# A change to a kernel

A Trainium2 kernel in raw Bass. Each change is traced through the code before it is run; then its result is given, and at the end why.

## The inputs

From the reference program:

~~~python
kernel_name = 'mk_xattn_ffn_d4_seqx_r8_74d624'
~~~

The reference program's inputs, by name, type and shape:

~~~text
x: float32 [64, 128, 128]
ctx_1024: float32 [64, 120, 128]
mask_BxS2_bf0: bool [64, 120]
mask_1x1xSxS2_ik0: int32 [1, 1, 128, 120]
L0_xattn_Wq: float32 [128, 128]
L0_xattn_bq: float32 [128]
L0_xattn_Wk: float32 [128, 128]
L0_xattn_bk: float32 [128]
L0_xattn_Wv: float32 [128, 128]
L0_xattn_bv: float32 [128]
L0_xattn_Wo: float32 [128, 128]
L0_xattn_bo: float32 [128]
L0_ffn_prototypes: float32 [32, 128]
L0_ffn_B: float32 [32, 16, 128]
L0_ffn_A: float32 [32, 128, 16]
L0_ffn_bias: float32 [32, 128]
L0_ffn_temp: float32 []
L1_xattn_wq: float32 [128, 128]
L1_xattn_bq: float32 [128]
L1_xattn_wk: float32 [128, 128]
L1_xattn_bk: float32 [128]
L1_xattn_wv: float32 [128, 128]
L1_xattn_bv: float32 [128]
L1_xattn_wo: float32 [128, 128]
L1_xattn_bo: float32 [128]
L1_ffn_shared_up: float32 [2, 64, 128]
L1_ffn_shared_down: float32 [2, 128, 64]
L1_ffn_routed_up: float32 [16, 64, 128]
L1_ffn_routed_down: float32 [16, 128, 64]
L1_ffn_router_w: float32 [16, 128]
L2_xattn_W_q: float32 [128, 128]
L2_xattn_b_q: float32 [128]
L2_xattn_W_k: float32 [128, 128]
L2_xattn_b_k: float32 [128]
L2_xattn_W_v: float32 [128, 128]
L2_xattn_b_v: float32 [128]
L2_xattn_W_o: float32 [128, 128]
L2_xattn_b_o: float32 [128]
L2_ffn_wg: float32 [128, 8]
L2_ffn_w1: float32 [8, 128, 512]
L2_ffn_b1: float32 [8, 512]
L2_ffn_w2: float32 [8, 512, 128]
L2_ffn_b2: float32 [8, 128]
L3_xattn_Wq: float32 [128, 128]
L3_xattn_Wk: float32 [128, 128]
L3_xattn_Wv: float32 [128, 128]
L3_xattn_Wo: float32 [128, 128]
L3_ffn_ln1_scale: float32 [128]
L3_ffn_ln1_shift: float32 [128]
L3_ffn_wq: float32 [128, 128]
L3_ffn_wk: float32 [128, 128]
L3_ffn_wv: float32 [128, 128]
L3_ffn_wo: float32 [128, 128]
L3_ffn_bo: float32 [128]
L3_ffn_ln2_scale: float32 [128]
L3_ffn_ln2_shift: float32 [128]
L3_ffn_gate_w: float32 [128, 8]
L3_ffn_w1: float32 [8, 128, 256]
L3_ffn_w2: float32 [8, 128, 256]
L3_ffn_w3: float32 [8, 256, 128]
~~~

## The kernel

This version passes the check below. Parts that the changes do not touch are left out, as marked.

~~~python
from contextlib import ExitStack
import concourse.bass as bass
import numpy as np
from concourse import mybir
F32 = mybir.dt.float32
BF16 = mybir.dt.bfloat16
F32R = mybir.dt.float32r
U8 = mybir.dt.uint8
I32 = mybir.dt.int32
ALU = mybir.AluOpType
ACT = mybir.ActivationFunctionType
AX = mybir.AxisListType
P = 128
D = 128
NB = 64
GB = 4
NG = NB // GB
GT = GB * P
NH = 16
HD = D // NH
KC = 120
STRIDE = 4
KCLS = KC // STRIDE
PARTS = 8
# ... lines 25 to 30 stand in the diff
    eng.wait_ge(sem, value)
class Namespace:
    pass
def allocator(nc, stack):
    numbers = []
    def zero_semaphores():
        numbers.sort()
        runs = []
        for n in numbers:
            if runs and runs[-1].stop == n:
                runs[-1] = range(runs[-1].start, n + 1)
            else:
                runs.append(range(n, n + 1))
        for run in runs:
            nc.gpsimd.sem_clear(run)
        nc.all_engine_barrier()
    stack.callback(zero_semaphores)
    def sb(name, shape, dt=F32):
        return stack.enter_context(nc.sbuf_tensor(name, shape, dt))
    def ps(name, shape, dt=F32):
        return stack.enter_context(nc.psum_tensor(name, shape, dt))
    def sem(name):
        handle = stack.enter_context(nc.semaphore(name))
        numbers.append(handle.num)
        return handle
    return sb, ps, sem
# ... lines 57 to 63 left out
def pairs_loop(eng, end, body):
    body(0)
    with eng.Fori(2, end - 1, 2) as g:
        body(g)
class Norm:
    def __init__(self, nc, R, sb, sem, name):
        self.nc, self.R = nc, R
        self.mean = sb(name + "_mean", [P, NB])
        self.rstd = sb(name + "_rstd", [P, NB])
        self.work = sb(name + "_work", [P, 4, NB])
        self.steps = sem(name + "_norm_steps")
        self.var_ready = sem(name + "_var_ready")
        self.std_ready = sem(name + "_std_ready")
    def vector(self, dve):
# ... lines 78 to 81 left out
        v.tensor_tensor(w[:, 1, :], s[:, :, 1], s[:, :, 4], ALU.subtract).then_inc(self.steps, 1)
        v.tensor_tensor(w[:, 2, :], s[:, :, 2], s[:, :, 5], ALU.add).then_inc(self.steps, 1)
        dve.wait_ge(self.steps, 3)
        v.tensor_scalar(self.mean[:], w[:, 0, :], 0.5, None, ALU.mult).then_inc(self.steps, 1)
        v.tensor_tensor(w[:, 3, :], w[:, 1, :], w[:, 1, :], ALU.mult).then_inc(self.steps, 1)
        dve.wait_ge(self.steps, 5)
        v.scalar_tensor_tensor(w[:, 0, :], w[:, 3, :], D / 4.0, w[:, 2, :], ALU.mult, ALU.add).then_inc(self.steps, 1)
        dve.wait_ge(self.steps, 6)
        v.tensor_scalar(w[:, 1, :], w[:, 0, :], 1.0 / D, EPS, ALU.mult, ALU.add).then_inc(self.var_ready, 1)
# ... lines 91 to 96 left out
    def apply(self, dve, g, h):
        for j in range(GB):
            b = g * GB + j
            last = self.nc.vector.tensor_scalar(h[:, j, :], self.R.x[:, b, :],
                                                self.mean[:, bass.ds(b, 1)], self.rstd[:, bass.ds(b, 1)],
                                                ALU.subtract, ALU.mult)
        return last
# ... lines 104 to 107 left out
def residual(nc, R, dve, sem, g, out, done):
    xg = R.x[:, bass.ds(g * GB, GB), :]
    nc.vector.tensor_tensor(xg, xg, out, ALU.add).then_inc(sem, 1)
    dve.wait_ge(sem, done)
    for j in range(GB):
        b = g * GB + j
        nc.vector.bn_stats(R.stats[:, b, :], R.x[:, b, :]).then_inc(R.stats_done, 1)
def load_phase(nc, R, I):
    with ExitStack() as stack:
# ... lines 117 to 122 stand in the diff
                for i in range(4):
                    q = slice(i * NB // 4, (i + 1) * NB // 4)
                    sp.dma_start(R.x[:, q, :], I["x"][:, q, :]).then_inc(x_in[i], 16)
# ... lines 126 to 133 stand in the diff
                    if b % (NB // 4) == 0:
                        dve.wait_ge(x_in[b // (NB // 4)], 16)
                    nc.vector.bn_stats(R.stats[:, b, :], R.x[:, b, :]).then_inc(R.stats_done, 1)
def renorm_phase(nc, R, out):
    view = out.rearrange("b t d -> t b d")
    with ExitStack() as stack:
        sb, ps, sem = allocator(nc, stack)
        norm = Norm(nc, R, sb, sem, "renorm")
        shift = sb("renorm_shift", [P, NB])
        y_ready, shift_ready = sem("y_ready"), sem("shift_ready")
        kept = [sem(f"kept{i}") for i in range(PARTS)]
        with nc.Block() as block:
            @block.sync
            def _(sp):
                for i in range(PARTS):
                    q = slice(i * NB // PARTS, (i + 1) * NB // PARTS)
                    sp.dma_start(view[:, q, :], R.x[:, q, :]).then_inc(kept[i], 16)
                for i in range(PARTS):
                    sp.wait_ge(kept[i], 16)
            @block.scalar
            def _(act):
                norm.scalar(act)
                act.wait_ge(shift_ready, 1)
                for i in range(PARTS):
                    act.wait_ge(kept[i], 16)
                    for b in range(i * NB // PARTS, (i + 1) * NB // PARTS):
                        nc.scalar.activation(R.x[:, b, :], R.x[:, b, :], ACT.Identity, scale=norm.rstd[:, b:b + 1],
                                             bias=shift[:, b:b + 1]).then_inc(y_ready, 1)
            @block.vector
            def _(dve):
                norm.vector(dve)
                nc.vector.scalar_tensor_tensor(shift[:], norm.mean[:], -1.0, norm.rstd[:], ALU.mult,
                                               ALU.mult).then_inc(shift_ready, 1)
                for b in range(NB):
                    dve.wait_ge(y_ready, b + 1)
                    nc.vector.bn_stats(R.stats[:, b, :], R.x[:, b, :]).then_inc(R.stats_done, 1)
def attention_phase(nc, R, I, name, wq, wk, wv, wo, bq=None, bk=None, bv=None, bo=None, hepos=False,
                    own_keys=False, mask=None, causal=None, pad=None, ln=None):
    packed = not hepos
    TR = 3 * 32
# ... lines 174 to 179 left out
    W = 4 * KN
    steps_of = ["ht", "k", "q", "v"] if own_keys else ["k", "ht", "q", "v"]
    slot_of = dict(zip(steps_of, (0, 1, 2, 3) if U == 1 else (0, 4, 8 if mask is not None else 7, 13) if not own_keys else (1, 4, 8, 13)))
    with ExitStack() as stack:
        sb, ps, sem = allocator(nc, stack)
        n_ = lambda s: f"{name}_{s}"
        norm = Norm(nc, R, sb, sem, name)
# ... lines 187 to 193 left out
        H = sb(n_("h"), [P, GB, D])
# ... lines 195 to 203 left out
        slots = sb(n_("slots"), [TR, 4] if packed else [P, 4, STRIDE])
# ... lines 205 to 237 left out
        h_ready, h_used = sem(n_("h_ready")), sem(n_("h_used"))
# ... lines 239 to 248 left out
        rd_ready, ct_ready, o_done, x_added = (sem(n_(s)) for s in ("rd_ready", "ct_ready", "o_done", "x_added"))
# ... lines 250 to 273 left out
        with nc.Block() as block:
# ... lines 275 to 327 left out
                    def pair(g):
                        ctx_load(g + 2, 0)
                        ctx_load(g + 3, 1)
# ... lines 331 to 333 left out
                def pair(g):
                    ctx_load(g + 2, 0)
                    stack_terms(g + 1, 1)
                    ctx_load(g + 3, 1)
                    stack_terms(g + 2, 0)
# ... lines 339 to 604 left out
            def _(pe):
# ... lines 606 to 633 left out
                def scores(g, s, par):
# ... lines 635 to 648 left out
                    if pad is not None:
                        b = g * GB + j
                        rows = padb[0:1, b, :].unsqueeze(1).to_broadcast([1, 4, KC])
# ... lines 652 to 726 left out
def ctx_count(g, par):
    return (g + 2 - par) * 8
# ... lines 729 to 737 stand in the diff
    m, eq, r = scratch
    bc = lambda a: a.unsqueeze(2).to_broadcast([P, NB, E])
    for it in range(k):
        link(v.tensor_reduce(m[:], cur, AX.X, ALU.max))
        link(v.tensor_tensor(eq[:], cur, bc(m[:]), ALU.is_equal))
        link(v.tensor_tensor(eq[:], eq[:], rank[:].unsqueeze(1).to_broadcast([P, NB, E]), ALU.mult))
        link(v.tensor_reduce(r[:], eq[:], AX.X, ALU.max))
        one = each[it] if each is not None else eq[:]
# ... lines 746 to 752 left out
def routing_part(nc, R, I, name, X, kind, wr, loads, extra, splits=()):
    E = X.E
    TOP = {"proto": 2, "shared": 4, "capacity": 2, "swiglu": 2}[kind]
    with ExitStack() as stack:
        sb, ps, sem = allocator(nc, stack)
        n_ = lambda s: f"{name}r_{s}"
# ... lines 759 to 765 stand in the diff
        ex = sb(n_("ex"), [P, NB, E])
        dist = sb(n_("dist"), [P, NB, E])
        TR = [ps(n_(f"tr{i}"), [P, 512]) for i in range(2)]
        LG = [ps(n_(f"lg{i}"), [P, GB, E]) for i in range(2)]
        small_in, big_in = sem(n_("small_in")), sem(n_("big_in"))
        raw = [sb(n_(f"raw{i}"), hi.shape) for i, (_, hi, _) in enumerate(splits)]
        raw_in = [sem(n_(f"raw_in{i}")) for i in range(len(splits))]
        high_ready, low_ready = sem(n_("high_ready")), sem(n_("low_ready"))
        h_ready, tr_ready, hs_ready, lg_ready, l_ready = (sem(n_(s)) for s in
                                                         ("h_ready", "tr_ready", "hs_ready", "lg_ready", "l_ready"))
        ht_in, chain, act_step, pe_step = [sem(n_(f"ht_in{i}")) for i in range(2)], sem(n_("chain")), sem(n_("act_step")), sem(n_("pe_step"))
        act_go, pe_go, scans, x2_ready = (sem(n_(s)) for s in ("act_go", "pe_go", "scans", "x2_ready"))
        if kind == "proto":
# ... lines 779 to 783 left out
            PQ = ps(n_("pq"), [P, E])
        if kind == "swiglu":
            lnc = sb(n_("lnc"), [P, 2])
        if kind == "capacity":
# ... lines 788 to 793 stand in the diff
            CUM = [ps(n_(f"cum{i}"), [P, NB * E]) for i in range(2)]
            TOT = [ps(n_("tot0"), [P, NB * E]), ps(n_("tot1"), [P, NB * E])]
        n_small = 2 + {"proto": 1, "shared": 0, "capacity": 1, "swiglu": 2}[kind]
        with nc.Block() as block:
            @block.sync
            def _(sp):
                sp.dma_start(WR[:], wr).then_inc(small_in, 16)
                sp.dma_start(rank[:], extra["rank"].to_broadcast([P, E])).then_inc(small_in, 16)
                if kind == "proto":
                    sp.dma_start(temp[:, 0:1], extra["temp"].to_broadcast([P, 1])).then_inc(small_in, 16)
                if kind == "swiglu":
                    for c in range(2):
                        sp.dma_start(lnc[:, c:c + 1], extra["ln"][c].rearrange("(p a) -> p a", a=1)).then_inc(small_in, 16)
                if kind == "capacity":
                    sp.dma_start(tri[:], I["tri"]).then_inc(small_in, 16)
                for i, (w, hi, lo) in enumerate(splits):
# ... lines 810 to 815 stand in the diff
                def pair(g):
                    keep(g, 0)
                    keep(g + 1, 1)
                pairs_loop(sp, NG, pair)
                for i in range(2):
                    sp.wait_ge(ht_in[i], 8 * NG)
                sp.wait_ge(big_in, 16 * len(loads))
            @block.gpsimd
            def _(pool):
                for i, (w, hi, lo) in enumerate(splits):
                    pool.wait_ge(high_ready, i + 1)
                    nc.gpsimd.tensor_tensor(lo[:], raw[i][:], hi[:].bitcast(F32), ALU.subtract).then_inc(low_ready, 1)
            @block.tensor
            def _(pe):
# ... lines 830 to 833 left out
                    t.matmul(PQ[:], R.ones[:], protoT2[:], start=True, stop=True).then_inc(pe_step, 1)
                def turn(g, par):
# ... lines 836 to 842 stand in the diff
                    at_least(pe, l_ready, g - 1)
                    for j in range(GB):
# ... lines 845 to 847 left out
                def pair(g):
                    turn(g + 1, 1)
# ... lines 850 to 856 stand in the diff
                if kind == "capacity":
                    for i in range(2):
# ... lines 859 to 862 left out
            @block.scalar
            def _(act):
                a = nc.scalar
                norm.scalar(act)
# ... lines 867 to 873 stand in the diff
                    else:
                        ins = a.activation(HS[par][:], TR[par][:], ACT.Copy)
                    ins.then_inc(hs_ready, 1)
                def lg(g, par):
                    act.wait_ge(lg_ready, g + 1)
                    a.activation(X.logits[:, bass.ds(g * GB, GB), :], LG[par][:], ACT.Copy).then_inc(l_ready, 1)
                hs(0, 0)
                def pair(g):
                    hs(g + 1, 1)
                    lg(g, 0)
                    hs(g + 2, 0)
                    lg(g + 1, 1)
# ... lines 886 to 898 left out
            def _(dve):
                v = nc.vector
                count = [0]
                def link(ins):
                    count[0] += 1
                    ins.then_inc(chain, 1)
                    dve.wait_ge(chain, count[0])
                norm.vector(dve)
                dve.wait_ge(small_in, 16 * n_small)
                if kind == "proto":
                    link(v.tensor_tensor(protoT2[:], WR[:], WR[:], ALU.mult))
                    dve.wait_ge(pe_step, 1)
                    link(v.tensor_copy(psq[:], PQ[:]))
                    link(v.tensor_scalar(temp[:, 1:2], temp[:, 0:1], -1.0, None, ALU.mult))
                    link(v.tensor_tensor(temp[:, 0:1], temp[:, 0:1], temp[:, 1:2], ALU.max))
                    link(v.tensor_scalar(temp[:, 0:1], temp[:, 0:1], 0.1, None, ALU.max))
# ... lines 915 to 920 stand in the diff
                        dve.wait_ge(h_ready, g + 1)
                        at_least(dve, x2_ready, (g - 1) * GB)
                        for j in range(GB):
                            b = g * GB + j
                            v.scalar_tensor_tensor(junk[:, par, j, :], H[par][:, j, :], 1.0, H[par][:, j, :], ALU.mult, ALU.mult,
                                                   accum_out=x2[:, bass.ds(b, 1)]).then_inc(x2_ready, 1)
                def pair(g):
                    ln_group(g, 0)
                    ln_group(g + 1, 1)
# ... lines 930 to 933 left out
                for i, (w, hi, lo) in enumerate(splits):
                    dve.wait_ge(raw_in[i], 16)
                    v.tensor_copy(hi[:], raw[i][:]).then_inc(high_ready, 1)
# ... lines 937 to 940 left out
                dve.wait_ge(l_ready, NG)
# ... lines 942 to 944 left out
                if kind == "proto":
# ... lines 946 to 957 left out
                    v.tensor_tensor(ex[:], dist[:], bc(m[:]), ALU.subtract).then_inc(act_go, 1)
                    dve.wait_ge(act_step, 2)
                else:
                    link(v.tensor_reduce(m[:], L[:], AX.X, ALU.max))
                    v.tensor_tensor(ex[:], L[:], bc(m[:]), ALU.subtract).then_inc(act_go, 1)
# ... lines 963 to 966 left out
                G = X.gates[:]
                if kind == "shared":
                    link(v.tensor_reduce(m[:], ex[:], AX.X, ALU.add))
                    link(v.tensor_tensor(G, G, ex[:], ALU.mult))
                else:
                    link(v.tensor_tensor(G, G, ex[:], ALU.mult))
                    link(v.tensor_reduce(m[:], G, AX.X, ALU.add))
                link(v.reciprocal(r[:], m[:]))
# ... lines 975 to 980 stand in the diff
                        dve.wait_ge(pe_step, i + 1)
                        link(v.tensor_copy(total[i][:], TOT[i][:].rearrange("p (b e) -> p b e", e=E)))
                        for e in range(E):
                            ins = v.tensor_tensor_scan(run[i][:, :, e], ones64[:], total[i][:, :, e], 0.0, ALU.mult,
# ... lines 985 to 991 left out
                        link(v.tensor_tensor(total[i][:], CUM[i][:].rearrange("p (b e) -> p b e", e=E), total[i][:],
                                             ALU.add))
                        if i == 1:
                            link(v.tensor_tensor(total[1][:], total[1][:],
# ... lines 996 to 1003 stand in the diff
    if before_lo is not None:
        before_lo()
    return t.matmul(out, w_hi, a_lo, start=False, stop=stop)
def gated_rows_phase(nc, R, I, name, kind):
    E = 32 if kind == "proto" else 16
    BL = 4 if kind == "proto" else 9
    UNG = 0 if kind == "proto" else 1
    AR = 4 if kind == "proto" else 6
    TERMS = 96 // E
    K3 = TERMS * E
    LAG = 2 if kind == "proto" else 3
    COPY_UNIT, SUM_UNIT, ADD_UNIT = (2, 3, 3) if kind == "proto" else (3, 4, 5)
    with ExitStack() as stack:
        sb, ps, sem = allocator(nc, stack)
        n_ = lambda s: f"{name}_{s}"
        X = Experts(nc, R, sb, sem, name, E)
        HI = {w: sb(n_(w + "hi"), [P, BL * P], F32R) for w in ("up", "down")}
        LO = {w: sb(n_(w + "lo"), [P, BL * P], F32R) for w in ("up", "down")}
        SEL = sb(n_("sel"), [K3, BL - UNG, P], BF16)
        loads = [(SEL[:], I[n_("sel")])]
        if kind == "proto":
            BI = sb(n_("bias"), [K3, D])
            BI3 = [sb(n_(f"bias{i}"), [K3, D], BF16) for i in range(3)]
            loads += [(BI[E * i:E * (i + 1), :], I[n_("bias")]) for i in range(TERMS)]
        extra = {"rank": I[f"rank{E}"], "temp": I["temp"] if kind == "proto" else None}
        splits = [(I[n_(w)], HI[w], LO[w]) for w in ("up", "down")]
# ... lines 1030 to 1034 left out
        XH = [sb(n_(f"xh{i}"), [P, GT], F32R) for i in range(2)]
        XL = [sb(n_(f"xl{i}"), [P, GT], F32R) for i in range(2)]
        A = [sb(n_(f"a{i}"), [P, GT]) for i in range(2)]
        AG = [sb(n_(f"ag{i}"), [P, GT]) for i in range(2)]
        AH = [sb(n_(f"ah{i}"), [P, GT], F32R) for i in range(AR)]
        AL = [sb(n_(f"al{i}"), [P, GT], F32R) for i in range(AR)]
        YS = [sb(n_(f"ys{i}"), [P, GT]) for i in range(2)]
        PU = [ps(n_(f"pu{i}"), [P, 512]) for i in range(2)]
        PG = [ps(n_(f"pg{i}"), [P, 512]) for i in range(2)]
        PO = [ps(n_(f"po{i}"), [P, GT]) for i in range(2)]
        PT3 = ps(n_("pt3"), [K3, GT], BF16)
        PX = ps(n_("px"), [P, GB, D])
        names = ("split", "gs_ready", "gt_psum", "gt_ready", "xh_ready", "xl_ready", "up_ready", "ge_ready", "a_ready",
                 "ag_ready", "hi_ready", "lo_ready", "dn_ready", "ys_ready", "px_ready", "x_added", "zeroed", "bias_split")
        Z = {s: sem(n_(s)) for s in names}
# ... lines 1050 to 1056 left out
        with nc.Block() as block:
            @block.gpsimd
            def _(pool):
                pool.wait_ge(Z["split"], 5)
                if TERMS > 3:
                    pool.wait_ge(Z["zeroed"], 1)
                def stage(g, par):
                    at_least(pool, Z["gt_psum"], g - 1)
                    src = g3[:, bass.ds(g * GB, GB), :, :].rearrange("p b t e -> p b (t e)")
                    nc.gpsimd.tensor_copy(GS[par][:], src).then_inc(Z["gs_ready"], 1)
                def pair(g):
                    stage(g, 0)
                    stage(g + 1, 1)
                pairs_loop(pool, NG, pair)
            @block.vector
            def _(dve):
# ... lines 1073 to 1076 left out
                    v.tensor_copy(XH[par][:], src).then_inc(Z["xh_ready"], 1)
                    dve.wait_ge(Z["xh_ready"], g + 1)
                    v.tensor_tensor(XL[par][:], src, XH[par][:].bitcast(F32), ALU.subtract).then_inc(Z["xl_ready"], 1)
# ... lines 1080 to 1108 left out
                def low(g, c, par):
                    n = g * BL + c
                    q = par * BL + c
                    dve.wait_ge(Z["hi_ready"], n + 1)
                    at_least(dve, Z["dn_ready"], n - AR + 1)
                    v.tensor_tensor(AL[q % AR][:], AG[q % 2][:], AH[q % AR][:].bitcast(F32),
                                    ALU.subtract).then_inc(Z["lo_ready"], 1)
# ... lines 1116 to 1137 left out
                def rows(g, c, par):
                    n = g * BL + c
                    q = par * BL + c
                    act.wait_ge(Z["up_ready"], n + 1)
                    at_least(act, Z["ag_ready"], n - 1)
                    a.activation(A[q % 2][:], PU[q % 2][:], func).then_inc(Z["a_ready"], 1)
                def high(g, c, par):
                    n = g * BL + c
                    q = par * BL + c
                    act.wait_ge(Z["ag_ready"], n + 1)
                    at_least(act, Z["dn_ready"], n - AR + 1)
                    a.activation(AH[q % AR][:], AG[q % 2][:], ACT.Copy).then_inc(Z["hi_ready"], 1)
                def sums(g, par):
                    act.wait_ge(Z["dn_ready"], (g + 1) * BL)
                    at_least(act, Z["px_ready"], g - 1)
                    a.activation(YS[par][:], PO[par][:], ACT.Copy).then_inc(Z["ys_ready"], 1)
# ... lines 1154 to 1204 left out
                def sums_turn(g, par):
                    pe.wait_ge(Z["ys_ready"], g + 1)
                    at_least(pe, Z["x_added"], g)
                    for j in range(GB):
                        last = t.transpose(PX[:, j, :], YS[par][:, j * P:(j + 1) * P], R.ident[:])
                    last.then_inc(Z["px_ready"], 1)
# ... lines 1211 to 1226 left out
def gated_outputs_phase(nc, R, I, name, kind, out=None):
    E = 8
    HB = 4 if kind == "capacity" else 2
    N = E * HB
    two = kind == "swiglu"
    LAG = 3 if two else 2
# ... lines 1233 to 1235 left out
    with ExitStack() as stack:
        sb, ps, sem = allocator(nc, stack)
        n_ = lambda s: f"{name}_{s}"
        X = Experts(nc, R, sb, sem, name, E)
        pieces = [("w1", N * P), ("wd", N * D)] + ([("w2", N * P)] if two else [])
        HI = {w: sb(n_(w + "hi"), [P, cols], F32R) for w, cols in pieces}
        LO = {w: sb(n_(w + "lo"), [P, cols], F32R) for w, cols in pieces}
        SEL = sb(n_("sel"), [K3, E, P], BF16)
        loads = [(SEL[:], I[n_("sel")])]
        if not two:
            B1, B2 = sb(n_("b1"), [P, N]), sb(n_("b2"), [P, E])
            loads += [(B1[:], I[n_("b1")]), (B2[:], I[n_("b2")])]
        extra = {"rank": I["rank8"], "cap": 2 * NB * P // E, "ln": (I["ln2_scale"], I["ln2_shift"]) if two else None}
        splits = [(I[n_(w)], HI[w], LO[w]) for w, _ in pieces]
# ... lines 1250 to 1254 left out
        XH = [sb(n_(f"xh{i}"), [P, GT], F32R) for i in range(2)]
        XL = [sb(n_(f"xl{i}"), [P, GT], F32R) for i in range(2)]
        A = [sb(n_(f"a{i}"), [P, GT]) for i in range(2)]
        AH = [sb(n_(f"ah{i}"), [P, GT], F32R) for i in range(4)]
        AL = [sb(n_(f"al{i}"), [P, GT], F32R) for i in range(4)]
        S = [sb(n_(f"s{i}"), [P, GT]) for i in range(2)] if two else None
        YG = [sb(n_(f"yg{i}"), [P, GT]) for i in range(2)]
        YA = [sb(n_(f"ya{i}"), [P, GT]) for i in range(2)]
        GX = [sb(n_(f"gx{i}"), [P, GT]) for i in range(2)]
        PU = [ps(n_(f"pu{i}"), [P, 512]) for i in range(2)]
        PV = [ps(n_(f"pv{i}"), [P, 512]) for i in range(2)] if two else None
        PY = [ps(n_(f"py{i}"), [P, GT]) for i in range(2)]
        PG = ps(n_("pg"), [P, GT])
        PT = ps(n_("pt"), [P, GB, D])
        Z = {s: sem(n_(s)) for s in ("split", "zeroed", "gs_ready", "gt_psum", "gt_ready", "xh_ready", "xl_ready",
                                     "up_ready", "s_ready", "a_ready", "hi_ready", "lo_ready", "dn_ready", "ge_ready",
                                     "gx_ready", "yg_ready", "ya_ready", "px_ready", "x_added", "presummed")}
# ... lines 1272 to 1280 left out
        with nc.Block() as block:
# ... lines 1282 to 1284 left out
                    def load(g, par):
                        sp.dma_start(KEPT[par][:], view[:, bass.ds(g * GB, GB), :]).then_inc(kept_in[par], 16)
# ... lines 1287 to 1293 left out
                    def pair(g):
                        turn_over(g, 0)
                        turn_over(g + 1, 1)
# ... lines 1297 to 1304 left out
            def _(pool):
# ... lines 1306 to 1310 left out
                def group(g, par, first, last):
                    if not last:
                        stage(g + 1, 1 - par)
                    for e in range(1, E):
                        pool.wait_ge(Z["yg_ready"], g * E + e + 1)
                        if e == 1:
                            at_least(pool, Z["px_ready"], g - 1)
                            ins = v.tensor_tensor(YA[par][:], YG[0][:], YG[1][:], ALU.add)
                        else:
                            pool.wait_ge(Z["ya_ready"], g * ADDS + e - 1)
                            ins = v.tensor_tensor(YA[par][:], YA[par][:], YG[e % 2][:], ALU.add)
# ... lines 1322 to 1329 left out
            def _(dve):
# ... lines 1331 to 1334 left out
                    v.tensor_copy(XH[par][:], src).then_inc(Z["xh_ready"], 1)
                    dve.wait_ge(Z["xh_ready"], g + 1)
                    v.tensor_tensor(XL[par][:], src, XH[par][:].bitcast(F32), ALU.subtract).then_inc(Z["xl_ready"], 1)
# ... lines 1338 to 1342 left out
                    v.tensor_tensor(A[s % 2][:], S[s % 2][:], PV[s % 2][:], ALU.mult).then_inc(Z["a_ready"], 1)
                def high(g, s):
                    n = g * N + s
                    dve.wait_ge(Z["a_ready"], n + 1)
                    at_least(dve, Z["dn_ready"], n - 3)
                    v.tensor_copy(AH[s % 4][:], A[s % 2][:]).then_inc(Z["hi_ready"], 1)
                def low(g, s):
                    n = g * N + s
                    dve.wait_ge(Z["hi_ready"], n + 1)
                    at_least(dve, Z["dn_ready"], n - 3)
                    v.tensor_tensor(AL[s % 4][:], A[s % 2][:], AH[s % 4][:].bitcast(F32),
                                    ALU.subtract).then_inc(Z["lo_ready"], 1)
                def weigh(g, u):
# ... lines 1356 to 1361 left out
                    if two:
                        ins = v.tensor_tensor(YG[e % 2][:], PY[e % 2][:], GX[e % 2][:], ALU.mult)
                    else:
                        ins = v.scalar_tensor_tensor(YG[e % 2][:], PY[e % 2][:], B2[:, e:e + 1], GX[e % 2][:], ALU.add, ALU.mult)
# ... lines 1366 to 1395 left out
                        v.tensor_tensor(KEPT[par][:], KEPT[par][:], PT[:], ALU.add).then_inc(Z["x_added"], 1)
# ... lines 1397 to 1412 left out
                def rows(g, s):
                    n = g * N + s
                    act.wait_ge(Z["up_ready"], n + 1)
                    if two:
                        at_least(act, Z["a_ready"], n - 1)
                        a.activation(S[s % 2][:], PU[s % 2][:], ACT.Silu).then_inc(Z["s_ready"], 1)
                    else:
                        at_least(act, Z["lo_ready"], n - 1)
                        a.activation(A[s % 2][:], PU[s % 2][:], ACT.Gelu, bias=B1[:, s:s + 1]).then_inc(Z["a_ready"], 1)
                def high(g, s):
                    n = g * N + s
                    act.wait_ge(Z["a_ready"], n + 1)
                    at_least(act, Z["dn_ready"], n - 3)
                    a.activation(AH[s % 4][:], A[s % 2][:], ACT.Copy).then_inc(Z["hi_ready"], 1)
# ... lines 1427 to 1454 left out
            def _(pe):
                t = nc.tensor
                def up(g, s, par):
                    n = g * N + s
                    at_least(pe, Z["a_ready"], n - 1)
                    if s == 0:
                        pe.wait_ge(Z["xh_ready"], g + 1)
                        pe.wait_ge(Z["xl_ready"], g + 1)
                    w = slice(s * P, (s + 1) * P)
                    last = three_passes(t, PU[s % 2][:], HI["w1"][:, w], LO["w1"][:, w], XH[par][:], XL[par][:])
                    if two:
                        last = three_passes(t, PV[s % 2][:], HI["w2"][:, w], LO["w2"][:, w], XH[par][:], XL[par][:])
                    last.then_inc(Z["up_ready"], 1)
                def down(g, s, par):
# ... lines 1469 to 1471 left out
                    pe.wait_ge(Z["hi_ready"], n + 1)
# ... lines 1473 to 1477 left out
                    three_passes(t, PY[e % 2][:], HI["wd"][:, w], LO["wd"][:, w], AH[s % 4][:], AL[s % 4][:],
                                 start=(c == 0), stop=(c == HB - 1),
                                 before_lo=lambda: pe.wait_ge(Z["lo_ready"], n + 1)).then_inc(Z["dn_ready"], 1)
# ... lines 1481 to 1486 left out
                def sums_turn(g, par, turned):
                    pe.wait_ge(Z["ya_ready"], (g + 1) * ADDS)
                    pe.wait_ge(Z["gt_ready"], turned)
                    for j in range(GB):
                        last = t.transpose(PT[:, j, :], YA[par][:, j * P:(j + 1) * P], R.ident[:])
                    last.then_inc(Z["px_ready"], 1)
                def group(g, par, first, last):
# ... lines 1494 to 1503 left out
                    if last:
                        for u in range(N - LAG, N):
                            down(g, u, par)
# ... lines 1507 to 1512 stand in the diff
        R = Namespace()
        R.x = sb("x", [P, NB, D])
        R.stats = sb("stats", [P, NB, 6])
        R.ident = sb("ident", [P, P])
        R.ident_bf = sb("ident_bf", [P, P], BF16)
# ... lines 1518 to 1523 stand in the diff
        gated_rows_phase(nc, R, I, "f0", "proto")
        attention_phase(nc, R, I, "a1", I["L1_xattn_wq"], I["L1_xattn_wk"], I["L1_xattn_wv"], I["L1_xattn_wo"],
                        I["L1_xattn_bq"], I["L1_xattn_bk"], I["L1_xattn_bv"], I["L1_xattn_bo"])
# ... lines 1527 to 1533 stand in the diff
        attention_phase(nc, R, I, "s3", I["L3_ffn_wq"], I["L3_ffn_wk"], I["L3_ffn_wv"], I["L3_ffn_wo"],
                        bo=I["L3_ffn_bo"], own_keys=True, causal=I["causal_own"],
                        ln=(I["L3_ffn_ln1_scale"], I["L3_ffn_ln1_shift"]))
        gated_outputs_phase(nc, R, I, "f3", "swiglu", out)
def laid_out(inputs):
# ... lines 1539 to 1572 left out
    up = np.concatenate([a["L1_ffn_shared_up"], a["L1_ffn_routed_up"]])
    down = np.concatenate([a["L1_ffn_shared_down"], a["L1_ffn_routed_down"]])
# ... lines 1575 to 1586 left out
    place = np.arange(P)
# ... lines 1588 to 1599 left out
    for n, e, blocks_, rows in (("f0", 32, 4, 16), ("f1", 16, 8, 64), ("f2", 8, 8, P), ("f3", 8, 8, P)):
# ... lines 1601 to 1605 left out
def kernel(**inputs):
# ... lines 1607 to 1609 left out
    arrays, I = {}, {}
    for name, a in laid_out(inputs).items():
        arrays["in_" + name] = a
        I[name] = nc.dram_tensor("in_" + name, a.shape, mybir.dt.from_np(a.dtype), kind="ExternalInput").ap()
# ... lines 1614 to 1617 left out
~~~

## The check

Each version is built for the chip and then run in the instruction-level simulator with its race detector on. The run must end, and the outputs must be finite and agree with the reference within bounds. A version can fail by a data race, a semaphore race, a deadlock, NaN or inf, wrong values, a read of memory that it has not written, or a refusal by the build. The simulator fills memory that was never written with NaN and refuses most reads of bytes that still belong to an earlier tile.

## Change 1, to the kernel above

~~~diff
--- before.py
+++ after.py
@@ -25,6 +25,8 @@
 EPS = 1e-5
 SCALE = float(HD) ** -0.5
 FAR = -1.0e30
+E2 = 8
+CAP = 2 * NB * P // E2
 def at_least(eng, sem, value):
     if isinstance(value, int) and value <= 0:
         return
@@ -117,6 +119,7 @@
         sb, ps, sem = allocator(nc, stack)
         x_in = [sem(f"load_x{i}") for i in range(4)]
         const_in = sem("load_const")
+        zero, zeros = sb("load_zero", [P, D]), sem("load_zeros")
         with nc.Block() as block:
             @block.sync
             def _(sp):
@@ -126,8 +129,14 @@
                 sp.dma_start(R.ident[:], I["ident"]).then_inc(const_in, 16)
                 sp.dma_start(R.ident_bf[:], I["ident_bf"]).then_inc(const_in, 16)
                 sp.wait_ge(const_in, 32)
+                sp.wait_ge(zeros, 1)
+                view = R.dispatched[0:E2 * CAP, :].rearrange("(i p r) d -> i p r d", p=P, r=16)
+                for i in range(E2 * CAP // (16 * P)):
+                    sp.dma_start(view[i], zero[:].unsqueeze(1).to_broadcast([P, 16, D])).then_inc(R.dispatch_zeroed, 16)
+                sp.wait_ge(R.dispatch_zeroed, 16 * (E2 * CAP // (16 * P)))
             @block.vector
             def _(dve):
+                nc.vector.memset(zero[:], 0.0).then_inc(zeros, 1)
                 nc.vector.memset(R.ones[:], 1.0)
                 nc.vector.memset(R.ones_bf[:], 1.0)
                 for b in range(NB):
@@ -729,9 +738,16 @@
 def v_broadcast(v):
     return v.rearrange("(a p) -> a p", a=1).to_broadcast([P, D])
 class Experts:
-    def __init__(self, nc, R, sb, sem, name, E):
+    def __init__(self, nc, R, sb, sem, name, E, by_rows=False):
         self.E = E
-        self.ht = sb(name + "_htall", [P, NB * P])
+        self.by_rows = by_rows
+        if by_rows:
+            self.rows = sb(name + "_rows", [P, NB, D])
+            self.slots = sb(name + "_slots", [P, 2, NB])
+            self.kept = sb(name + "_kept", [P, 2, NB])
+            self.weight = sb(name + "_weight", [P, 2, NB])
+        else:
+            self.ht = sb(name + "_htall", [P, NB * P])
         self.logits = sb(name + "_logits", [P, NB, E])
         self.gates = sb(name + "_gates", [P, NB, E])
 def top_choices(nc, v, link, X, cur, scratch, rank, E, k, chosen, each=None):
@@ -759,7 +775,7 @@
         norm = Norm(nc, R, sb, sem, n_("n"))
         WR = sb(n_("wr"), [P, E])
         rank = sb(n_("rank"), [P, E])
-        H = [sb(n_(f"h{i}"), [P, GB, D]) for i in range(2)]
+        H = None if X.by_rows else [sb(n_(f"h{i}"), [P, GB, D]) for i in range(2)]
         HS = [sb(n_(f"hs{i}"), [P, GT]) for i in range(2)]
         m, r = sb(n_("m"), [P, NB]), sb(n_("r"), [P, NB])
         eq = sb(n_("eq"), [P, NB, E])
@@ -788,6 +804,7 @@
             one = [sb(n_(f"one{i}"), [P, NB, E]) for i in range(2)]
             oneb = [sb(n_(f"oneb{i}"), [P, NB, E], BF16) for i in range(2)]
             tri = sb(n_("tri"), [P, P], BF16)
+            first = sb(n_("first"), [P, E])
             total = [sb(n_(f"total{i}"), [P, NB, E]) for i in range(2)]
             run = [sb(n_(f"run{i}"), [P, NB, E]) for i in range(2)]
             ones64 = sb(n_("ones64"), [P, NB])
@@ -810,6 +827,9 @@
                     sp.dma_start(raw[i][:], w).then_inc(raw_in[i], 16)
                 for t, w in loads:
                     sp.dma_start(t, w).then_inc(big_in, 16)
+                if X.by_rows:
+                    sp.wait_ge(big_in, 16 * len(loads))
+                    return
                 def keep(g, par):
                     sp.wait_ge(hs_ready, g + 1)
                     sp.dma_start(X.ht[:, bass.ds(g * GT, GT)], HS[par][:]).then_inc(ht_in[par], 16)
@@ -836,7 +856,8 @@
                     pe.wait_ge(h_ready, g + 1)
                     at_least(pe, hs_ready, g - 1)
                     for j in range(GB):
-                        last = t.transpose(TR[par][:, j * P:(j + 1) * P], H[par][:, j, :], R.ident[:])
+                        h = X.rows[:, g * GB + j, :] if X.by_rows else H[par][:, j, :]
+                        last = t.transpose(TR[par][:, j * P:(j + 1) * P], h, R.ident[:])
                     last.then_inc(tr_ready, 1)
                 def scores(g, par):
                     pe.wait_ge(hs_ready, g + 1)
@@ -850,7 +871,11 @@
                     scores(g, 0)
                     turn(g + 2, 0)
                     scores(g + 1, 1)
-                pairs_loop(pe, NG - 2, pair)
+                if X.by_rows:
+                    for g in range(0, NG - 2, 2):
+                        pair(g)
+                else:
+                    pairs_loop(pe, NG - 2, pair)
                 turn(NG - 1, 1)
                 scores(NG - 2, 0)
                 scores(NG - 1, 1)
@@ -867,7 +892,8 @@
                 act.wait_ge(small_in, 16 * n_small)
                 def hs(g, par):
                     act.wait_ge(tr_ready, g + 1)
-                    at_least(act, ht_in[par], (g - par) * 8)
+                    if not X.by_rows:
+                        at_least(act, ht_in[par], (g - par) * 8)
                     at_least(act, lg_ready, g - 1)
                     if kind == "swiglu":
                         ins = a.activation(HS[par][:], TR[par][:], ACT.Identity, scale=lnc[:, 0:1], bias=lnc[:, 1:2])
@@ -915,6 +941,9 @@
                     link(v.reciprocal(temp[:, 1:2], temp[:, 0:1]))
                     link(v.tensor_scalar(temp[:, 1:2], temp[:, 1:2], -1.0, None, ALU.mult))
                 def ln_group(g, par):
+                    if X.by_rows:
+                        norm.apply(dve, g, X.rows[:, bass.ds(g * GB, GB), :]).then_inc(h_ready, 1)
+                        return
                     at_least(dve, tr_ready, g - 1)
                     norm.apply(dve, g, H[par]).then_inc(h_ready, 1)
                     if kind == "proto":
@@ -975,6 +1004,8 @@
                 link(v.tensor_tensor(G, G, bc(r[:]), ALU.mult))
                 if kind == "capacity":
                     link(v.memset(ones64[:], 1.0))
+                    link(v.tensor_scalar(first[:], rank[:], -float(extra["cap"]), float(E * extra["cap"] - 1), ALU.mult,
+                                         ALU.add))
                     for i in range(2):
                         v.tensor_copy(oneb[i][:], one[i][:]).then_inc(pe_go, 1)
                     for i in range(2):
@@ -996,8 +1027,13 @@
                                                  run[0][:, NB - 1, :].unsqueeze(1).to_broadcast([P, NB, E]), ALU.add))
                         link(v.scalar_tensor_tensor(one[i][:], total[i][:], float(extra["cap"]) + 0.5, one[i][:],
                                                     ALU.is_lt, ALU.mult))
-                    link(v.tensor_tensor(one[0][:], one[0][:], one[1][:], ALU.add))
-                    link(v.tensor_tensor(G, G, one[0][:], ALU.mult))
+                        link(v.tensor_reduce(X.kept[:, i, :], one[i][:], AX.X, ALU.add))
+                        link(v.tensor_tensor(total[i][:], total[i][:], first[:].unsqueeze(1).to_broadcast([P, NB, E]),
+                                             ALU.add))
+                        link(v.tensor_tensor(total[i][:], total[i][:], one[i][:], ALU.mult))
+                        link(v.tensor_reduce(X.slots[:, i, :], total[i][:], AX.X, ALU.add))
+                        link(v.tensor_tensor(one[i][:], one[i][:], G, ALU.mult))
+                        link(v.tensor_reduce(X.weight[:, i, :], one[i][:], AX.X, ALU.add))
 def three_passes(t, out, w_hi, w_lo, a_hi, a_lo, start=True, stop=True, before_lo=None):
     t.matmul(out, w_hi, a_hi, start=start, stop=False)
     t.matmul(out, w_lo, a_hi, start=False, stop=False)
@@ -1507,6 +1543,201 @@
                         sums_turn(g, par, g + 1)
                 gates_turn(0, 0)
                 groups_loop(pe, group)
+def dispatched_experts_phase(nc, R, I, name):
+    E = E2
+    HB = 4
+    TR = 512
+    NT = E * CAP // TR
+    N = NT * HB
+    LAG = 2
+    with ExitStack() as stack:
+        sb, ps, sem = allocator(nc, stack)
+        n_ = lambda s: f"{name}_{s}"
+        X = Experts(nc, R, sb, sem, name, E, by_rows=True)
+        HI = {w: sb(n_(w + "hi"), [P, E * HB * P], F32R) for w in ("w1", "wd")}
+        LO = {w: sb(n_(w + "lo"), [P, E * HB * P], F32R) for w in ("w1", "wd")}
+        B1, B2 = sb(n_("b1"), [P, E * HB]), sb(n_("b2"), [P, E])
+        loads = [(B1[:], I[n_("b1")]), (B2[:], I[n_("b2")])]
+        extra = {"rank": I["rank8"], "cap": CAP}
+        splits = [(I[n_(w)], HI[w], LO[w]) for w in ("w1", "wd")]
+        routing_part(nc, R, I, name, X, "capacity", I[n_("router")], loads, extra, splits)
+        spare_i = sb(n_("spare_i"), [P, 2, NB], I32)
+        spare = sb(n_("spare"), [P, 2, NB])
+        place = sb(n_("place"), [P, 2, NB], I32)
+        source = sb(n_("source"), [P, 2, NB], I32)
+        XR = [sb(n_(f"xr{i}"), [P, 4, D]) for i in range(2)]
+        XH = [sb(n_(f"xh{i}"), [P, TR], F32R) for i in range(2)]
+        XL = [sb(n_(f"xl{i}"), [P, TR], F32R) for i in range(2)]
+        A = [sb(n_(f"a{i}"), [P, TR]) for i in range(2)]
+        AH = [sb(n_(f"ah{i}"), [P, TR], F32R) for i in range(3)]
+        AL = [sb(n_(f"al{i}"), [P, TR], F32R) for i in range(3)]
+        YS = sb(n_("ys"), [P, TR])
+        YO = [sb(n_(f"yo{i}"), [P, 4, D]) for i in range(2)]
+        YG = X.rows
+        PU = [ps(n_(f"pu{i}"), [P, TR]) for i in range(2)]
+        PY = [ps(n_(f"py{i}"), [P, TR]) for i in range(2)]
+        PX = [ps(n_(f"px{i}"), [P, TR]) for i in range(2)]
+        PO = [ps(n_(f"po{i}"), [P, 4, D]) for i in range(2)]
+        spare_ready, index, placed = sem(n_("spare_ready")), sem(n_("index")), sem(n_("placed"))
+        scattered, gathered = sem(n_("scattered")), [sem(n_(f"gathered{i}")) for i in range(2)]
+        xr_in, stored = ([sem(n_(f"{s}{i}")) for i in range(2)] for s in ("xr_in", "stored"))
+        Z = {s: sem(n_(s)) for s in ("px_ready", "xh_ready", "xl_ready", "up_ready", "a_ready", "hi_ready", "lo_ready",
+                                     "dn_ready", "ys_ready", "po_ready", "yo_ready", "first_added", "x_added")}
+        tile_of = lambda rows, t: rows[t * TR:(t + 1) * TR, :].rearrange("(p r) d -> p r d", r=4)
+        def unit(n):
+            return n // HB // (NT // E) * HB + n % HB
+        with nc.Block() as block:
+            @block.gpsimd
+            def _(pool):
+                nc.gpsimd.iota(spare_i[:], [[NB * P, 2], [P, NB]], base=E * CAP, channel_multiplier=1).then_inc(spare_ready, 1)
+                pool.wait_ge(placed, 2)
+                pool.wait_ge(R.dispatch_zeroed, 16 * (E * CAP // (16 * P)))
+                for i in range(2):
+                    for b in range(NB):
+                        nc.gpsimd.indirect_dma_start(
+                            out=R.dispatched[:, :], out_offset=bass.IndirectOffsetOnAxis(ap=place[:, i, b:b + 1], axis=0),
+                            in_=X.rows[:, b, :], in_offset=None).then_inc(scattered, 16)
+                for i in range(2):
+                    pool.wait_ge(stored[i], 8 * NT)
+                for b in range(NB):
+                    if b == 32:
+                        pool.wait_ge(Z["x_added"], 32)
+                    for i in range(2):
+                        nc.gpsimd.indirect_dma_start(
+                            out=YG[:, 2 * (b % 32) + i, :], out_offset=None, in_=R.expert_rows[:, :],
+                            in_offset=bass.IndirectOffsetOnAxis(ap=source[:, i, b:b + 1], axis=0)).then_inc(gathered[b % 2], 16)
+            @block.sync
+            def _(sp):
+                def load(t):
+                    at_least(sp, Z["px_ready"], t - 1)
+                    sp.dma_start(XR[t % 2][:], tile_of(R.dispatched, t)).then_inc(xr_in[t % 2], 16)
+                sp.wait_ge(scattered, 16 * 2 * NB)
+                load(0)
+                load(1)
+                for t in range(NT):
+                    if t + 2 < NT:
+                        load(t + 2)
+                    sp.wait_ge(Z["yo_ready"], t + 1)
+                    sp.dma_start(tile_of(R.expert_rows, t), YO[t % 2][:]).then_inc(stored[t % 2], 16)
+            @block.vector
+            def _(dve):
+                v = nc.vector
+                def split_low(t):
+                    dve.wait_ge(Z["xh_ready"], t + 1)
+                    v.tensor_tensor(XL[t % 2][:], PX[t % 2][:], XH[t % 2][:].bitcast(F32), ALU.subtract).then_inc(Z["xl_ready"], 1)
+                def high(n):
+                    dve.wait_ge(Z["a_ready"], n + 1)
+                    at_least(dve, Z["dn_ready"], n - 2)
+                    v.tensor_copy(AH[n % 3][:], A[n % 2][:]).then_inc(Z["hi_ready"], 1)
+                def low(n):
+                    dve.wait_ge(Z["hi_ready"], n + 1)
+                    v.tensor_tensor(AL[n % 3][:], A[n % 2][:], AH[n % 3][:].bitcast(F32),
+                                    ALU.subtract).then_inc(Z["lo_ready"], 1)
+                dve.wait_ge(spare_ready, 1)
+                v.tensor_copy(spare[:], spare_i[:]).then_inc(index, 1)
+                dve.wait_ge(index, 1)
+                v.tensor_copy(source[:], X.slots[:]).then_inc(placed, 1)
+                v.tensor_tensor(X.kept[:], X.kept[:], spare[:], ALU.mult).then_inc(index, 1)
+                v.tensor_tensor(spare[:], spare[:], X.slots[:], ALU.add).then_inc(index, 1)
+                dve.wait_ge(index, 3)
+                v.tensor_tensor(place[:], spare[:], X.kept[:], ALU.subtract).then_inc(placed, 1)
+                split_low(0)
+                for n in range(N):
+                    high(n)
+                    low(n)
+                    if n % HB == 2 and n // HB + 1 < NT:
+                        split_low(n // HB + 1)
+                for b in range(NB):
+                    dve.wait_ge(gathered[b % 2], 32 * (b // 2 + 1))
+                    x = R.x[:, b, :]
+                    v.scalar_tensor_tensor(x, YG[:, 2 * (b % 32), :], X.weight[:, 0, b:b + 1], x, ALU.mult,
+                                           ALU.add).then_inc(Z["first_added"], 1)
+                    dve.wait_ge(Z["first_added"], b + 1)
+                    v.scalar_tensor_tensor(x, YG[:, 2 * (b % 32) + 1, :], X.weight[:, 1, b:b + 1], x, ALU.mult,
+                                           ALU.add).then_inc(Z["x_added"], 1)
+                    if b > 0:
+                        dve.wait_ge(Z["x_added"], b)
+                        v.bn_stats(R.stats[:, b - 1, :], R.x[:, b - 1, :]).then_inc(R.stats_done, 1)
+                dve.wait_ge(Z["x_added"], NB)
+                v.bn_stats(R.stats[:, NB - 1, :], R.x[:, NB - 1, :]).then_inc(R.stats_done, 1)
+            @block.scalar
+            def _(act):
+                a = nc.scalar
+                def split_high(t):
+                    act.wait_ge(Z["px_ready"], t + 1)
+                    at_least(act, Z["up_ready"], (t - 1) * HB)
+                    a.activation(XH[t % 2][:], PX[t % 2][:], ACT.Copy).then_inc(Z["xh_ready"], 1)
+                def rows(n):
+                    act.wait_ge(Z["up_ready"], n + 1)
+                    at_least(act, Z["lo_ready"], n - 1)
+                    a.activation(A[n % 2][:], PU[n % 2][:], ACT.Gelu, bias=B1[:, unit(n):unit(n) + 1]).then_inc(Z["a_ready"], 1)
+                def sums(t):
+                    e = t // (NT // E)
+                    act.wait_ge(Z["dn_ready"], (t + 1) * HB)
+                    at_least(act, Z["po_ready"], t)
+                    a.activation(YS[:], PY[t % 2][:], ACT.Identity, bias=B2[:, e:e + 1]).then_inc(Z["ys_ready"], 1)
+                def outs(t):
+                    act.wait_ge(Z["po_ready"], t + 1)
+                    at_least(act, stored[t % 2], (t // 2) * 16)
+                    a.activation(YO[t % 2][:], PO[t % 2][:], ACT.Copy).then_inc(Z["yo_ready"], 1)
+                split_high(0)
+                for n in range(N):
+                    t, c = n // HB, n % HB
+                    rows(n)
+                    if c == 1 and t + 1 < NT:
+                        split_high(t + 1)
+                    if c == LAG and t > 0:
+                        sums(t - 1)
+                    if c == 3 and t > 0:
+                        outs(t - 1)
+                sums(NT - 1)
+                outs(NT - 1)
+            @block.tensor
+            def _(pe):
+                t_ = nc.tensor
+                def rows_turn(t):
+                    pe.wait_ge(xr_in[t % 2], 16 * (t // 2 + 1))
+                    at_least(pe, Z["xl_ready"], t - 1)
+                    for j in range(4):
+                        last = t_.transpose(PX[t % 2][:, j * P:(j + 1) * P], XR[t % 2][:, j, :], R.ident[:])
+                    last.then_inc(Z["px_ready"], 1)
+                def weights(n):
+                    return slice(unit(n) * P, (unit(n) + 1) * P)
+                def up(n):
+                    t = n // HB
+                    at_least(pe, Z["a_ready"], n - 1)
+                    pe.wait_ge(Z["xl_ready"], t + 1)
+                    w = weights(n)
+                    three_passes(t_, PU[n % 2][:], HI["w1"][:, w], LO["w1"][:, w], XH[t % 2][:],
+                                 XL[t % 2][:]).then_inc(Z["up_ready"], 1)
+                def down(n):
+                    t, c = n // HB, n % HB
+                    w = weights(n)
+                    pe.wait_ge(Z["hi_ready"], n + 1)
+                    if c == 0:
+                        at_least(pe, Z["ys_ready"], t - 1)
+                    three_passes(t_, PY[t % 2][:], HI["wd"][:, w], LO["wd"][:, w], AH[n % 3][:], AL[n % 3][:],
+                                 start=(c == 0), stop=(c == HB - 1),
+                                 before_lo=lambda: pe.wait_ge(Z["lo_ready"], n + 1)).then_inc(Z["dn_ready"], 1)
+                def sums_turn(t):
+                    pe.wait_ge(Z["ys_ready"], t + 1)
+                    at_least(pe, Z["yo_ready"], t - 1)
+                    for j in range(4):
+                        last = t_.transpose(PO[t % 2][:, j, :], YS[:, j * P:(j + 1) * P], R.ident[:])
+                    last.then_inc(Z["po_ready"], 1)
+                rows_turn(0)
+                for n in range(N):
+                    t, c = n // HB, n % HB
+                    up(n)
+                    if c == 0 and t + 1 < NT:
+                        rows_turn(t + 1)
+                    if n >= LAG:
+                        down(n - LAG)
+                    if c == 3 and t > 0:
+                        sums_turn(t - 1)
+                for n in range(N - LAG, N):
+                    down(n)
+                sums_turn(NT - 1)
 def build(nc, I, out):
     with ExitStack() as stack:
         sb, ps, sem = allocator(nc, stack)
@@ -1518,6 +1749,9 @@
         R.ones = sb("ones", [P, P])
         R.ones_bf = sb("ones_bf", [P, P], BF16)
         R.stats_done = sem("stats_done")
+        R.dispatched = nc.dram_tensor("dispatched", [E2 * CAP + 2 * NB * P, D], F32).ap()
+        R.expert_rows = nc.dram_tensor("expert_rows", [E2 * CAP, D], F32).ap()
+        R.dispatch_zeroed = sem("dispatch_zeroed")
         load_phase(nc, R, I)
         attention_phase(nc, R, I, "a0", I["L0_xattn_Wq"], I["L0_xattn_Wk"], I["L0_xattn_Wv"], I["L0_xattn_Wo"],
                         I["L0_xattn_bq"], I["L0_xattn_bk"], I["L0_xattn_bv"], I["L0_xattn_bo"], hepos=True, pad=I["pad"])
@@ -1527,7 +1761,7 @@
         gated_rows_phase(nc, R, I, "f1", "shared")
         attention_phase(nc, R, I, "a2", I["L2_xattn_W_q"], I["L2_xattn_W_k"], I["L2_xattn_W_v"], I["L2_xattn_W_o"],
                         I["L2_xattn_b_q"], I["L2_xattn_b_k"], I["L2_xattn_b_v"], I["L2_xattn_b_o"], mask=I["mask"])
-        gated_outputs_phase(nc, R, I, "f2", "capacity")
+        dispatched_experts_phase(nc, R, I, "f2")
         attention_phase(nc, R, I, "a3", I["L3_xattn_Wq"], I["L3_xattn_Wk"], I["L3_xattn_Wv"], I["L3_xattn_Wo"],
                         causal=I["causal_ctx"])
         renorm_phase(nc, R, out)
~~~

### Trace

1. The hunks in order.
 - Constants: E2=8, CAP=2·64·128/8=2048.
 - load_phase: `zero` [P,D], semaphore `zeros`, eight DMAs into `R.dispatched`, `R.dispatch_zeroed`.
 - Experts: `rows`, `slots`, `kept`, `weight` in place of `ht`.
 - routing_part: H dropped, `first` added, SP returns early, PE reads `X.rows`, PE loop unrolled, `ht_in` wait skipped, `ln_group` writes `X.rows`, tail forms kept/slots/weight.
 - New phase: scatter, expert tiles, gather; 8 PSUM tiles; semaphores `scattered`, `gathered[2]`, `xr_in[2]`, `stored[2]`, Z.
 - build: two DRAM tensors and one outer semaphore; f2 calls the new phase.

2. Zero fill. 16384/(16·128)=8 DMAs reach 128, and both waits name 128. `sp.wait_ge(zeros, 1)` covers the memset. The semaphore belongs to the outer allocator, so inner phase clears do not touch it. Zeroing is ordered before the scatter.

3. Does dropping H and `ht_in` lose a guard? `X.rows` has one place per group, so nothing is overwritten. PE turn(g) still has `pe.wait_ge(h_ready, g + 1)`. HS[par] is rewritten by hs(g) after `at_least(act, lg_ready, g - 1)`, so scores(g-2) is finished; the removed wait only protected the DMA out of HS, which SP no longer issues. The PE loop runs g=0,2..12, then turn(15), the same trips as pairs_loop to NG-2=14.

4. Slot arithmetic. With rank = E-e (its making is left out, but first-tie selection through a max wants it), `first` = -2048(8-e)+16383 = 2048e-1. A position 1..2048 gives rows 2048e..2048e+2047. A dropped choice gives slot 0, kept 0, weight 0. Each step is in `link`, which waits. `run[0]` is not altered by the i=0 additions, so the i=1 offset is intact.

5. Index arithmetic. Spare rows run 16384 + 8192i + 128b + p, at most 32767, and dispatched has 32768 rows. place = spare + slots - kept·spare is slots or spare, exact in fp32. The `X.kept` product reads spare and the next instruction overwrites spare on the same Vector queue. Is that unsafe? It is a write after a read, and no result of the first is read until `index` 3. The tensors have the same layout, so the later write likely trails the read, but no wait orders the two. No failure is followed from it.

6. Space. Persistent: x 32K, stats and constants 3K, rows 32K, slots/kept/weight 1.5K, logits and gates 4K, HI/LO 64K: about 137K. Routing adds raw 32K, HS 4K and roughly 22K of [P,NB,E] work, near 195K against about 208K, and ht (32K), H and SEL went away in exchange. The later part adds about 38K after routing's stack ends. PSUM: PU, PY, PX, PO, two each at 2 KiB, exactly 8 banks.

7. Scatter. 128 indirect DMAs increment `scattered`; SP waits 16·2·64=2048, the full total, so no partial count passes. Destination rows are distinct within and between DMAs. `X.rows` is overwritten by gathers only after `stored[i]` reaches 8·32=256 for both parities, which follows SP's scattered wait.

8. Expert loop, t=0, 1, 31. load(t+2) waits px_ready t+1, so XR[t%2] has been read and xr_in of that parity has been consumed. One load per `xr_in` semaphore is in flight. PX: rows_turn(t+1) waits xl_ready t. XH: split_high(t) waits up_ready 4(t-1). A: lo_ready n-1. AH and AL: dn_ready n-2, three slots. PU: a_ready n-1. PY: ys_ready t-1. YS: po_ready t. PO: yo_ready t-1. YO: `at_least(act, stored[t % 2], (t // 2) * 16)`, so one store per semaphore is in flight too.

9. Is there a cycle? PE at n=4t runs rows_turn(t+1), needing load(t+1), issued by SP at iteration t-1 before its yo wait for t-1. ACT sums(t-1) at n=4t+2 needs dn 4t, given by down(4t-1) at PE n=4t+1. down(4t) needs ys_ready t-1, already reached at the previous tile. sums_turn(t-1) at n=4t+3 needs ys_ready t, set at ACT n=4t+2. outs(t-1) follows rows(4t+3), whose up precedes it. DVE split_low(t+1) after low(4t+2) needs xh_ready t+2 from ACT n=4t+1. No cycle.

10. unit(n): n=0..15 gives 0..3 repeated over four tiles, n=16 gives 4, n=127 gives 31. Weights and B1 columns are right.

11. Gather. Pool issues, for b=0..31, two DMAs each with `.then_inc(gathered[b % 2], 16)` and no wait between them; the only stop is `if b == 32`. DVE waits `gathered[b % 2], 32 * (b // 2 + 1)`. For b=0 the threshold is 32 on gathered[0]. DMAs in flight that increment gathered[0]: b=0 (32), b=2 (32), b=4 ... b=30, 16 values of b, 512 counts. Can 32 be reached without both b=0 DMAs landing? As the Trainium skill's DMA page says, each of 16 engines posts its own +1, and two DMAs in flight on one semaphore can fill each other's count; nothing orders completion across the engines. So, for instance, 30 counts of b=0 and 2 of b=2 meet the wait.

12. Does any line close that? The two-DMA sum for one b alone would be safe. Between b and b+2 Pool has no wait on x_added or gathered. The b==32 wait `Z["x_added"], 32` protects slot reuse (2·(b%32)+i), and after it b=32..63 repeats the same overlap: threshold 32·17=544 with 512 more counts in flight. Unlike step 8's pairs, parity here gives two semaphores for 32 outstanding blocks. DVE may then read YG slot 0 before it has landed: a wait that different increments can meet.

13. The tail otherwise: the second stt waits first_added b+1, bn_stats waits x_added b, and the last waits 64. Source row 0 for dropped choices is written and weighted by 0, hence finite.

14. Weighing: arithmetic, space, expert pipeline and scatter hold. The gather's shared semaphore has no closing line, and the overlap exists on every schedule from b=0 and b=2 onward. A detector that tracks which increments meet a wait should report it as a semaphore race, ahead of the YG data race that follows from it. The remaining doubt is whether DMAs of one Pool queue are treated as ordered.

Verdict before the run: it fails with a semaphore race (chance of passing: 22 in 100).

### Result

The version failed with a semaphore race.

~~~text
SemaphoreRace: DVE (I-15059) waits for semaphore $222 f2_gathered0 >= 32, which can be met by Pool (I-13835) (incremented it to 16), Pool (I-13838) (incremented it to 32) and also by Pool (I-13871) (incremented it to 112), Pool (I-13874) (incremented it to 128): on hardware the wait may pass after either.
~~~

## Trying a fix

Steps 11 and 12 found this. DVE's wait for 32 on `f2_gathered0` counts block 0's increments to 16 and 32; those to 112 and 128 are block 6's. Pool must hold each block until its parity's previous block has landed; only two semaphores are then needed.

~~~diff
--- before.py
+++ after.py
@@ -1603,4 +1603,5 @@
                     if b == 32:
                         pool.wait_ge(Z["x_added"], 32)
+                    at_least(pool, gathered[b % 2], 32 * (b // 2))
                     for i in range(2):
                         nc.gpsimd.indirect_dma_start(
~~~

Before block b, Pool waits for exactly all earlier increments of that parity, 32 per block, so later increments follow those that DVE's wait counted. Block 63 waits for 992 and DVE finally for 1024. Pool needs nothing from DVE except the existing wait at b = 32, whose 32 blocks are already issued, so no cycle arises. Space and semaphore counts are unchanged. What remains is a hidden fault in the gather's data or the later phases. Chance of passing: 85 in 100.

The patched version stopped with an error in the simulator.

~~~text
RuntimeError: Attempt to update semaphore #221 f3_a_ready but it's being used by a software dma
~~~

### A second try, on top of the first

The first fault is gone: no wait is reported, and the run now goes on to f3, where another fault shows that it hid. The message names #221 as `f3_a_ready`, a compute semaphore. In f2, #222 was `f2_gathered0`; `scattered` and `gathered1` are created directly before and after it, so #221 is likely one of these. Pool's indirect DMAs increment all three, and the phase's allocator clears and frees them at its end. Clearing the value leaves the number with the software DMA, so f3 may not increment it from a compute engine. The fault came with the change's new Pool DMAs, whatever the numbering. The three numbers must never pass to a later phase: create them in `build`, beside `R.dispatch_zeroed`. `dispatch_zeroed`, `xr_in` and `stored` belong to SP's DMAs and stay.

~~~diff
--- before.py
+++ after.py
@@ -1580,5 +1580,5 @@
         PO = [ps(n_(f"po{i}"), [P, 4, D]) for i in range(2)]
         spare_ready, index, placed = sem(n_("spare_ready")), sem(n_("index")), sem(n_("placed"))
-        scattered, gathered = sem(n_("scattered")), [sem(n_(f"gathered{i}")) for i in range(2)]
+        scattered, gathered = R.scattered, R.gathered
         xr_in, stored = ([sem(n_(f"{s}{i}")) for i in range(2)] for s in ("xr_in", "stored"))
         Z = {s: sem(n_(s)) for s in ("px_ready", "xh_ready", "xl_ready", "up_ready", "a_ready", "hi_ready", "lo_ready",
@@ -1754,4 +1754,5 @@
         R.expert_rows = nc.dram_tensor("expert_rows", [E2 * CAP, D], F32).ap()
         R.dispatch_zeroed = sem("dispatch_zeroed")
+        R.scattered, R.gathered = sem("scattered"), [sem(f"gathered{i}") for i in range(2)]
         load_phase(nc, R, I)
         attention_phase(nc, R, I, "a0", I["L0_xattn_Wq"], I["L0_xattn_Wk"], I["L0_xattn_Wv"], I["L0_xattn_Wo"],
~~~

The three semaphores now live until the kernel ends, so no compute instruction can receive their numbers. Each starts at 0 and serves f2 alone, so the thresholds 2048, 32 · (b // 2) and 32 · (b // 2 + 1) stay. Every other phase has three fewer semaphores to draw from, and the left-out ones may need many. Values after f2 are still unchecked. Both risks look moderate. Chance of passing: 83 in 100.

The patched version passed the check.

The pass confirms both patches together. The first alone was run and no longer met the reported semaphore race; the second was not run without the first. The patched version was not run on a chip. Which semaphore held #221 stays open. It cures both faults, but leaves at most two blocks' gathers in flight instead of up to 32. Try 1's "Pool must hold each block" is false: enough separate semaphores would also do. Try 2's "must never pass to a later phase" is too wide: the message bars an update of a number in software DMA use.

## Why change 1 failed

As the Trainium skill's DMA page says, 16 engines finish independently, and two DMAs in flight on one semaphore can fill each other's count. Of such DMAs, an increment that a wait did not count is safe only if it is ordered after the wait or after the increments that the wait counted. Before the change f2 had neither these gathers nor DVE's wait for them.

The second rule is about a number's owner. The simulator refuses a compute engine's update of a semaphore number that is still in software DMA use, and the phase's clear and free did not end that use. The same page asks for a dedicated semaphore for DMA. The second patch does this by holding the three in the outer allocator.

The first fault could harm a chip too: DVE could add rows that have not landed (not run). For the second, only the simulator's refusal is shown.

The trace in hindsight. Step 11 decided it, by finding 512 counts of `gathered[0]` in flight behind a threshold of 32; step 12 rightly found no closing wait. The trace missed the second fault: step 2 looked at the lifetime of `dispatch_zeroed`, but no step asked who gets the numbers of `scattered` and `gathered` after f2. One number is off: step 6 says "about 38K", but the listed buffers sum to about 36K (2 index, 4 XR, 8 XH/XL, 4 A, 12 AH/AL, 2 YS, 4 YO), which changes nothing. The result settles step 14's doubt: DMAs of one Pool queue are not taken as completing in order. Step 4's rank layout was assumed from left-out lines.

To carry over. When a change adds a stream of DMAs with per-block waits, count how many blocks can be in flight on each completion semaphore; a threshold for one block is sound only if a later block's increments on it are ordered after that wait or after the increments it counted. For DMAs issued from Pool, also ask which later phase inherits the semaphore's number.
